# A change to a kernel

A Trainium2 kernel in raw Bass. Each change is traced through the code before it is run; then its result is given, and at the end why.

## The inputs

From the reference program:

~~~python
kernel_name = 'mk_gnn_ffn_d1_gnn_r8_32ab7c'
~~~

The reference program's inputs, by name, type and shape:

~~~text
x: float32 [12500, 256]
src: int32 [212500]
dst: int32 [212500]
L0_gnn_W_layer: float32 [256, 256]
L0_gnn_b_layer: float32 [256]
L0_gnn_w_a1: float32 [1, 256]
L0_gnn_b_a1: float32 [1]
L0_gnn_w_a2: float32 [1, 256]
L0_gnn_b_a2: float32 [1]
L0_ffn_W_gat: float32 [256, 16]
L0_ffn_att_src: float32 [4, 4]
L0_ffn_att_dst: float32 [4, 4]
L0_ffn_b_gat: float32 [16]
L0_ffn_ln_gamma: float32 [16]
L0_ffn_ln_beta: float32 [16]
L0_ffn_W1: float32 [4, 256, 512]
L0_ffn_b1: float32 [4, 512]
L0_ffn_W2: float32 [4, 512, 256]
L0_ffn_b2: float32 [4, 256]
L0_ffn_edge_index: int32 [2, 131072]
~~~

## The kernel

This version passes the check below. Parts that the changes do not touch are left out, as marked.

~~~python
from contextlib import ExitStack, contextmanager
import numpy as np
import concourse.bass as bass
from concourse import mybir
FP32 = mybir.dt.float32
I32 = mybir.dt.int32
BF16 = mybir.dt.bfloat16
ALU = mybir.AluOpType
ACT = mybir.ActivationFunctionType
AX = mybir.AxisListType
P = 128
NODES = 12500
D = 256
TILES = -(-NODES // P)
# ... lines 15 to 24 left out
TAG_FLOAT = float(np.array([TAG], np.int32).view(np.float32)[0])
LOW = (1 << 14) - 1
PAD_ROW = PADDED - 1
GW_IN = 24
ROW = D + 1
# ... lines 30 to 35 left out
        self.steps = U * -(-(self.tiles + TILES - 1) // U)
        self.jj = -(-(self.cols + TILES) // P)
        self.q = self.jj * P
GNN, GATE = Graph(212500), Graph(131072)
# ... lines 40 to 45 stand in the diff
        self.sem, self.base, self.local = sem, start, 0
        self.made = 0
    def add(self, ins, k=1):
        ins.then_inc(self.sem, k)
        return self.pass_by(k)
    def pass_by(self, k=1):
        self.local += k
# ... lines 53 to 55 left out
    def n(self):
        return self.base + self.local
@contextmanager
def loop(eng, count, *tallies):
    starts, made = [t.n for t, _ in tallies], [t.made for t, _ in tallies]
    with eng.Fori(0, count) as i:
        for (t, per), s in zip(tallies, starts):
            t.base, t.local = s + i * per, 0
        yield i
    for (t, per), s, m in zip(tallies, starts, made):
        assert t.made - m == per, (t.made - m, per)
        t.base, t.local, t.made = s + count * per, 0, m + count * per
# ... lines 68 to 70 left out
def turn_buffers():
    c, order = 0, []
    for k in range(1, 11):
        c = (c + k) % 2
    c = (c + 1 + 11) % 2
    for k in range(12, 19):
        c = (c + 1) % 2
        order.append(c)
        c = (c + 1 + (k - 12)) % 2
        order.append(c)
        c = (c + 1 + 10) % 2
    order.append(c)
    return order
def program(nc, a, out, consts):
    ctx = ExitStack()
    with ctx:
        def sb(name, shape, dt=FP32):
            return ctx.enter_context(nc.sbuf_tensor(name, shape, dt))
        def sem(name):
            return ctx.enter_context(nc.semaphore(name))
# ... lines 91 to 93 left out
        stash = dram("stash", (GNN.steps // 8, P, 8, D))
        x1_rows = dram("x1_rows", (PADDED, D))
        xT_tiles = dram("xT_tiles", (TILES, P, 2 * P))
        gate_table = dram("gate_table", (PADDED, GW_IN))
        y_rows = dram("y_rows", (PADDED, EXPERTS * D))
# ... lines 99 to 101 left out
        R1 = sb("R1", [P, GATE.q * GW_IN])
        WK = sb("WK", [P, 17552])
        FK = sb("FK", [P, GATE.q])
        FI = sb("FI", [P, GATE.q])
        S, E, A = WK[:, 0:4112], WK[:, 4112:11792], WK[:, 11792:17552]
        sort_bufs = [S[:, 0:W], S[:, W:2 * W]]
        spare = E[:, 0:1024]
        XR = R1[:, 0:TILES * D].rearrange("p (t d) -> p t d", d=D)
        ACC = R1[:, 0:TILES * 257].rearrange("p (t d) -> p t d", d=257)
        G = R1[:, :].rearrange("p (q w) -> p q w", w=GW_IN)
        KS = A[:, 0:GNN.q]
        GI, SC = A[:, GNN.q:2 * GNN.q], A[:, 2 * GNN.q:3 * GNN.q]
        ident, iota_row = sb("ident", [P, P]), sb("iota_row", [P, P])
        signs, part_id = sb("signs", [P, 8]), sb("part_id", [P, 1])
        stat = sb("stat", [P, TILES, 2])
        rstd, shift = sb("rstd", [P, TILES]), sb("shift", [P, TILES])
        eps = sb("eps", [P, 1])
        att, att_prod = sb("att", [P, 2, HE]), sb("att_prod", [P, 2, HE])
        gate_w = sb("gate_w", [P, 2, GW_IN])
        idx_slots = sb("idx_slots", [P, U], I32)
# ... lines 122 to 127 stand in the diff
        step_blocks = sb("step_blocks", [1, P], I32)
        col, row, carry = sb("col", [P, 2]), sb("row", [1, 2 * P]), sb("carry", [1, P + 1])
        ccol = sb("ccol", [P, 1])
        ps = ctx.enter_context(nc.psum_tensor("ps", [P, 8 * 512], FP32))
        nb = A[:, GNN.q:]
        xn = [nb[:, s * 256:(s + 1) * 256] for s in range(2)]
        xT = [nb[:, 512 + s * 256:768 + s * 256] for s in range(2)]
# ... lines 135 to 144 stand in the diff
        consts_in, w_in = sem("consts_in"), sem("w_in")
        x_in = [sem(f"x_in{c}") for c in range(7)]
# ... lines 147 to 152 stand in the diff
        rows_out = [sem(f"rows_out{s}") for s in range(2)]
        stashed = [sem(f"stashed{h}") for h in range(2)]
        rows_in = [sem(f"rows_in{h}") for h in range(4)]
# ... lines 156 to 184 left out
        NP2 = TILES // 2
# ... lines 186 to 189 left out
        row_bufs = [v.rearrange("p (s w) -> p s w", w=257) for v in
                (S[:, 0:U * 257], E[:, 2048:2048 + U * 257])]
        hot = E[:, 0:U * P].rearrange("p (s n) -> p s n", n=P)
        c_scan = [R1[:, R1_FREE + U * ROW + i * P:R1_FREE + U * ROW + (i + 1) * P] for i in range(8)]
        c_scan += [E[:, 6160 + i * P:6160 + (i + 1) * P] for i in range(8)]
# ... lines 195 to 198 left out
        SEVEN = 7
# ... lines 200 to 205 left out
        w2 = WK[:, 4096:8192].rearrange("p (c d) -> p c d", d=D)
# ... lines 207 to 210 left out
        b1_cols = sb("b1_cols", [P, 16])
        keep, block_rows = FI, f_scan[12]
        last_col, last_row = sb("last_col", [P, 1], I32), sb("last_row", [1, TILES], I32)
        plain_hot = E[:, 0:U * P // 2].bitcast(BF16).rearrange("p (s n) -> p s n", n=P)
        parts = WK[:, 16640:17120].bitcast(BF16).rearrange("p (h s k w) -> p h s k w", h=2, k=3, w=20)
        rest = WK[:, 17120:17440].rearrange("p (h s w) -> p h s w", h=2, w=20)
        def last_sums(eng, kind, i):
            _, lasts = nc.values_load_multi_w_load_instructions(
                last_row[0:1, bass.ds(i * 7, 7)], engines=[kind], min_val=0, max_val=GATE.steps - 1,
                skip_runtime_bounds_check_because="a count of steps minus one, raised to zero at least")
            copy = eng.tensor_copy if kind == mybir.EngineType.DVE else eng.copy
            for s in range(7):
                copy(sums[:, bass.ds(i * 7 + s, 1), :].rearrange("p o w -> p (o w)"),
                     R1[:, bass.ds(lasts[s] * GW_IN, 20)]).then_inc(sums_taken, 1)
        def messages(eng, hd):
            part = G[:, :, hd * 4:hd * 4 + 4]
            return eng.tensor_tensor(part, part, G[:, :, HE + hd:HE + hd + 1].broadcast_to([P, GATE.q, 4]), ALU.mult)
        def tiles_of(first, n):
            return WK[:, first:first + TILES * n].rearrange("p (t n) -> p t n", n=n)
# ... lines 230 to 240 left out
        def _(sp):
            for dst_, src_ in ((ident, consts["ident"]), (iota_row, consts["iota_row"]),
                               (signs, consts["signs"]), (part_id, consts["part_id"])):
                sp.dma_start(dst_[:, :], src_).then_inc(consts_in, 16)
            sp.wait_ge(filled, 4)
            def load_keys(rows, cols, parts):
                n = rows.shape[0] // parts
                r, c = (sort_bufs[i].bitcast(I32) for i in range(2))
                sp.dma_start(r[0:parts, 0:n], rows.rearrange("(p c) -> p c", p=parts)).then_inc(keys_in, 16)
# ... lines 250 to 269 stand in the diff
                    sp.dma_start(table[bass.ds((pair * 2 + s) * P, P), :], lin[s][:, 0:width]).then_inc(rows_out[s], 16)
                    if table is h_table:
                        sp.dma_start(table[bass.ds((pair * 2 + s) * P + PADDED, P), :],
                                     lin[s][:, 1:1 + width]).then_inc(rows_out[s], 16)
            with sp.Fori(0, NP2) as i:
# ... lines 275 to 278 left out
            for w, name in enumerate(("att_src", "att_dst")):
                sp.dma_start(att[:, w, :], a[name].rearrange("h e -> (h e)").partition_broadcast(P)).then_inc(gate_w_in, 16)
            sp.wait_ge(ones_set, 1)
            def rows_back(j, h):
                sp.wait_ge(stashed[h % 2], (2 * j + h // 2 + 1) * 16)
                sp.dma_start(row_bufs[h // 2][:, 8 * (h % 2):8 * (h % 2) + 8, 0:D],
                             stash[bass.ds(4 * j + h, 1)].rearrange("o p s d -> p (o s) d")).then_inc(rows_in[h], 16)
            for h in range(4):
                rows_back(0, h)
            with sp.Fori(1, GNN.steps // 32) as i:
# ... lines 289 to 291 left out
            sp.wait_ge(summed, GNN.steps)
            for s in range(2):
                sp.dma_start(xin[s], x_tiles[:, 7 * s:7 * s + 7, :]).then_inc(residual_in[s], 16)
            with sp.Fori(0, 5) as i:
                for s in range(2):
                    sp.wait_ge(residual_used, 2 * i + s + 1)
                    sp.dma_start(xin[s], x_tiles[:, bass.ds((2 * i + 2 + s) * 7, 7), :]).then_inc(residual_in[s], 16)
# ... lines 299 to 304 left out
            for c in range(7):
                sp.wait_ge(residual_used, 2 * c + 2)
                sp.dma_start(x1_view[:, 14 * c:14 * c + 14, :], ACC[:, 14 * c:14 * c + 14, 0:D]).then_inc(x1_out, 16)
            table_view = gate_table.rearrange("(t p) w -> p t w", p=P)
            with sp.Fori(0, SEVENS // 2) as i:
                for s in range(2):
                    g = 2 * i + s
                    sp.wait_ge(xT7_ready, 4 * g + 4)
                    sp.dma_start(xT_tiles[bass.ds(g * SEVEN, SEVEN), :, :].rearrange("t p n -> p t n"),
# ... lines 314 to 325 left out
            sp.dma_start(b1_cols[:, :], a["b1"].rearrange("e f -> (e f)").rearrange("(c p) -> p c", p=P),
                         allow_slow_non_contiguous=True).then_inc(weights_in, 16)
            sp.dma_start(b2_all.rearrange("p e d -> p (e d)"),
                         a["b2"].rearrange("e d -> (e d)").partition_broadcast(P)).then_inc(weights_in, 16)
            def load_xe(g, s):
                sp.dma_start(xe[:, s].rearrange("p t k n -> p t (k n)"),
                             xT_tiles[bass.ds(g * 2, 2), :, :].rearrange("t p n -> p t n")).then_inc(xe_in[s], 16)
# ... lines 333 to 342 left out
            with sp.Fori(0, GROUPS // 2 - 1) as i:
# ... lines 344 to 355 left out
            sp.dma_start(block_rows, gate_blocks_f[0, :].partition_broadcast(P)).then_inc(gate_in, 16)
            sp.wait_ge(blocks_ready, 3)
            sp.dma_start(last_steps, last_col[0:TILES, :],
                         allow_slow_non_contiguous=True).then_inc(gate_in, 16)
            sp.wait_ge(gate_in, 80)
            sp.dma_start(last_row[:, :], last_steps.rearrange("t o -> o t"),
                         allow_slow_non_contiguous=True).then_inc(gate_in, 16)
            sp.wait_ge(blocks_ready, 4)
            for ap_, name in ((gat_bias, "b_gat"), (gamma, "ln_gamma"), (beta, "ln_beta")):
                sp.dma_start(ap_, a[name].partition_broadcast(P)).then_inc(gates_need, 16)
# ... lines 366 to 369 left out
            def load_mix(g, s, n=MIXED):
                for buf, rows_ in ((yin[s], y_rows), (x1in[s], x1_rows)):
                    sp.dma_start(buf[:, 0:n, :], rows_[bass.ds(g * MIXED * P, n * P), :].rearrange(
# ... lines 373 to 375 left out
            with sp.Fori(1, MIXES // RING) as i:
# ... lines 377 to 382 left out
        def _(pool):
            r, c = (sort_bufs[i].bitcast(I32) for i in range(2))
            pool.memset(zero[:, :], 0.0)
# ... lines 386 to 391 stand in the diff
                                        ).then_inc(landed[s], 16)
            for s in range(2):
                pool.wait_ge(rows_out[s], 32 * NP2)
            def gather_half(i, h, first):
                pool.wait_ge(idx_staged, 2 * i + h + 1)
                if not first:
                    pool.wait_ge(stashed[h], i * 16)
                    pool.wait_ge(scores_kept, 2 * i + h - 1)
                n = bass.ds(2 * i + h, 1) if not first else slice(h, h + 1)
# ... lines 401 to 405 left out
            with pool.Fori(1, GNN.steps // U) as i:
# ... lines 407 to 413 left out
            turns, before = GATE.steps // U, GNN.steps // U
            staged, kept = Tally(idx_staged, 2 + 2 * before), Tally(rows_kept)
            def stage_gate(i, h):
                return staged.add(pool.tensor_copy(idx_slots[:, 8 * h:8 * h + 8],
                                                   FI.bitcast(I32)[:, bass.ds(i * U + 8 * h, 8)]))
            def keep_gate(i, h):
                for s in range(8 * h, 8 * h + 8):
                    pool.wait_ge(landed[s], (i + 1 + before) * 16)
                return kept.add(pool.tensor_copy(G[:, bass.ds(i * U + 8 * h, 8), :], gate_slots[:, 8 * h:8 * h + 8, :]))
# ... lines 423 to 429 left out
            with loop(pool, turns - 1, (staged, 2), (kept, 2)) as i:
# ... lines 431 to 440 left out
            def rest_of(i, h):
                pool.wait_ge(high_ready, 2 * i + h + 1)
                pool.tensor_tensor(rest[:, h], G[:, bass.ds(i * U + 8 * h, 8), 0:20], parts[:, h, :, 0, :],
                                   ALU.subtract).then_inc(rest_ready, 1)
            def low(i, h):
                pool.wait_ge(middle_ready, 2 * i + h + 1)
                pool.tensor_tensor(parts[:, h, :, 2, :], rest[:, h], parts[:, h, :, 1, :],
                                   ALU.subtract).then_inc(low_ready, 1)
            rest_of(0, 0)
            with pool.Fori(0, GATE.steps // U) as i:
                low(i, 0)
                rest_of(i, 1)
                low(i, 1)
# ... lines 454 to 468 stand in the diff
                                      bias=shift[:, bass.ds(t, 1)], scale=rstd[:, bass.ds(t, 1)])
            def norm_x(t, s, first=False):
                if not first:
                    act.wait_ge(xn_turned, t - 1)
                normalise(xn[s], XR, t).then_inc(xn_ready, 1)
            def keep_xT(t, s, first=False):
                act.wait_ge(xn_turned, t + 1)
                if not first:
                    act.wait_ge(lin_ready, t - 1)
                act.copy(xT[s], psT[s]).then_inc(xT_ready, 1)
            def keep_lin(t, s, i=None):
                act.wait_ge(lin_ready, t + 1)
                if i is not None:
                    act.wait_ge(rows_out[s], i * 32)
                act.copy(lin[s], psL[s]).then_inc(lin_copied, 1)
# ... lines 484 to 486 left out
            with act.Fori(1, NP2 - 1) as i:
# ... lines 488 to 492 left out
            keep_lin(TILES - 2, 0, NP2 - 1)
            keep_lin(TILES - 1, 1, NP2 - 1)
            act.wait_ge(idx_ready, 1)
            def stage(i, h):
                act.copy(idx_slots[:, 8 * h:8 * h + 8], GI.bitcast(I32)[:, bass.ds(i * U + 8 * h, 8)]).then_inc(idx_staged, 1)
            def gathered(i):
                for h in range(2):
                    for s in range(8 * h, 8 * h + 8):
                        act.wait_ge(landed[s], (i + 1) * 16)
                    act.dma_start(stash[bass.ds(2 * i + h, 1)].rearrange("o p s d -> p (o s) d"),
                                  first_rows[:, 8 * h:8 * h + 8, 0:D]).then_inc(stashed[h], 16)
                    act.copy(SC[:, bass.ds(i * U + 8 * h, 8)],
                             first_rows[:, 8 * h:8 * h + 8, D]).then_inc(scores_kept, 1)
# ... lines 506 to 522 left out
            act.wait_ge(stat_ready, 2)
            act.activation(rstd[:, :], stat[:, :, 1], ACT.Sqrt, bias=eps[:, :]).then_inc(std_ready, 1)
            act.wait_ge(std_ready, 4)
            def normalise_seven(g, s, first):
                if not first:
                    act.wait_ge(norm_turned, 4 * g - 4)
                for z in range(SEVEN):
                    normalise(norm7[s][:, z * D:(z + 1) * D], ACC, g * SEVEN + z).then_inc(norm_ready, 1)
            def keep_table(g, s, i):
# ... lines 532 to 534 left out
                act.copy(table7[s], ps7[s]).then_inc(table_ready, 1)
# ... lines 536 to 549 left out
            def gelu(n, e, first):
                if not first:
                    act.wait_ge(y_ready, n - 1)
                for f in range(4):
                    act.wait_ge(hid_ready, n * 4 + (f | 1) + 1)
                    act.activation(hidT[:, e % 2, f, :], ps[:, (e % 2) * 1024 + f * 256:(e % 2) * 1024 + (f + 1) * 256],
                                   ACT.Gelu, bias=b1_cols[:, 4 * e + f:4 * e + f + 1]).then_inc(gelu_done, 1)
# ... lines 557 to 565 left out
            def high(i, h, first=False):
                if not first:
                    act.wait_ge(agg_ready, 2 * i + h - 1)
                act.copy(parts[:, h, :, 0, :], G[:, bass.ds(i * U + 8 * h, 8), 0:20]).then_inc(high_ready, 1)
            def middle(i, h):
                act.wait_ge(rest_ready, 2 * i + h + 1)
                act.copy(parts[:, h, :, 1, :], rest[:, h]).then_inc(middle_ready, 1)
            def keep_sums(i, h):
                act.wait_ge(agg_ready, 2 * i + h + 1)
                act.copy(G[:, bass.ds(i * U + 8 * h, 8), 0:20],
# ... lines 576 to 582 left out
            with act.Fori(1, GATE.steps // U) as i:
# ... lines 584 to 591 left out
            with act.Fori(0, TILES // 14) as i:
                last_sums(act, mybir.EngineType.Activation, 2 * i + 1)
            act.wait_ge(exp_ready, CHUNKS + HEADS + 1)
            act.activation(mu, var, ACT.Sqrt, bias=eps[:, :]).then_inc(exp_done, 1)
            act.wait_ge(exp_ready, CHUNKS + HEADS + 2)
            act.activation(gates, scores, ACT.Exp).then_inc(exp_done, 1)
            with act.Fori(0, MIXES // RING) as i:
                for s in range(RING):
                    g = RING * i + s
                    act.wait_ge(fin_ready, MIXED * (g + 1))
                    act.dma_start(out[bass.ds(g * MIXED * P, MIXED * P), :].rearrange("(t p) d -> p t d", p=P),
# ... lines 603 to 609 left out
        def _(dve):
            done, ask = Tally(dve_done), Tally(to_turn)
            def link(ins, tally=None):
                tally = tally or done
                dve.wait_ge(tally.sem, tally.add(ins))
            back = Tally(turned)
            def answer(n=1):
# ... lines 617 to 632 stand in the diff
                link(dve.tensor_tensor(mean, bn[:, :, 1], bn[:, :, 4], ALU.add))
                link(dve.tensor_scalar(mean, mean, 0.5, None, ALU.mult))
                link(dve.tensor_tensor(var_, var_, var_, ALU.mult))
                link(dve.tensor_tensor(bn[:, :, 2], bn[:, :, 2], bn[:, :, 5], ALU.add))
                link(dve.tensor_scalar(bn[:, :, 2], bn[:, :, 2], 1.0 / D, None, ALU.mult))
                link(dve.scalar_tensor_tensor(var_, var_, 0.25, bn[:, :, 2], ALU.mult, ALU.add))
            def scales(std_count):
# ... lines 640 to 652 stand in the diff
                r, c = (sort_bufs[i].bitcast(I32) for i in range(2))
                link(dve.tensor_scalar(c[0:parts, 0:n], c[0:parts, 0:n], 1, None, ALU.add))
                link(dve.tensor_scalar(r, r, 14, TAG, ALU.logical_shift_left, ALU.bitwise_or))
                link(dve.tensor_tensor(r, r, c, ALU.bitwise_or))
                def stage(j, tally=None):
                    (lo, hi), (olo, ohi) = halves(sort_bufs[cur[0]], j), halves(sort_bufs[1 - cur[0]], j)
                    done.add(dve.tensor_tensor(olo, lo, hi, ALU.min))
                    link(dve.tensor_tensor(ohi, lo, hi, ALU.max), tally)
                    cur[0] = 1 - cur[0]
                def directed_stage(j, k):
# ... lines 663 to 665 left out
                    for d in range(2):
                        lo, hi = va[:, :, d, :, 0, :], va[:, :, d, :, 1, :]
                        done.add(dve.tensor_tensor(vb[:, :, d, :, d, :], lo, hi, ALU.min))
                        done.add(dve.tensor_tensor(vb[:, :, d, :, 1 - d, :], lo, hi, ALU.max))
                    dve.wait_ge(dve_done, done.n)
                    cur[0] = 1 - cur[0]
                def flip(k, tally=None):
                    link(dve.tensor_scalar(sort_bufs[1 - cur[0]], sort_bufs[cur[0]], signs[:, k - 11:k - 10],
                                           None, ALU.mult), tally)
                    cur[0] = 1 - cur[0]
# ... lines 676 to 681 stand in the diff
                for k in range(12, 19):
                    flip(k, ask)
                    m = k - 12
                    for h in range(2):
                        answer()
                        lo, hi = halves(ps[:, h * 1024:(h + 1) * 1024], m)
                        olo, ohi = halves(sort_bufs[1 - cur[0]][:, h * 1024:(h + 1) * 1024], m)
                        sv = spare[:, h * 512:(h + 1) * 512].rearrange("p (x l) -> p x l", l=1 << m)
                        link(dve.tensor_copy(sv, hi))
                        done.add(dve.tensor_tensor(olo, lo, sv, ALU.min))
                        link(dve.tensor_tensor(ohi, lo, sv, ALU.max), ask if m == 0 and h else None)
# ... lines 693 to 698 left out
                    done.add(dve.tensor_tensor(o[:, 0:1024], ps[:, 0:1024], spare, ALU.min))
# ... lines 700 to 704 left out
            def spread(g, keys):
# ... lines 706 to 709 left out
                bufs = [E[:, i * g.q:(i + 1) * g.q].bitcast(I32) for i in range(4)]
                cu, at = keys.bitcast(I32), -1
                for bit in range(6, -1, -1):
# ... lines 713 to 720 left out
                    if not bit:
                        link(dve.tensor_copy(o[:, 0:by], new[:, 0:by]))
                    link(dve.tensor_tensor(o[:, by:], new[:, by:], moving[:, :-by], ALU.bitwise_or))
# ... lines 724 to 730 stand in the diff
                e0, e1, e2 = (scratch[:, i * g.q:(i + 1) * g.q].bitcast(I32) for i in range(3))
                link(dve.tensor_scalar(e0, k_int, LOW, None, ALU.bitwise_and))
                link(dve.tensor_scalar(e1, k_int, 14, LOW, ALU.logical_shift_right, ALU.bitwise_and))
                link(dve.tensor_scalar(e2, e0, 0, None, ALU.is_equal))
                link(dve.tensor_scalar(e1, e1, 1 + PADDED if g is GNN else 1, None, ALU.add))
                link(dve.tensor_tensor(e1, e1, e2, ALU.mult))
                link(dve.tensor_tensor(e0, e0, e1, ALU.add))
                last(dve.tensor_scalar(dest.bitcast(I32), e0, -1, 0, ALU.add, ALU.max))
            for s in range(2):
                dve.wait_ge(rows_out[s], 32 * NP2)
            gather_index(GNN, KS, GI, E, lambda ins: ins.then_inc(idx_ready, 1))
            link(dve.memset(SC[:, GNN.steps:], 0.0))
# ... lines 743 to 747 left out
            sort(GATE)
            spread(GATE, FK[:, :])
            gather_index(GATE, FK[:, :], FI[:, :], E, link)
            dve.wait_ge(gate_w_in, 48)
            for w in range(2):
                link(dve.tensor_tensor(att_prod[:, :, :], gate_w[:, :, 0:HE], att[:, w:w + 1, :].broadcast_to([P, 2, HE]), ALU.mult))
                link(dve.tensor_reduce(gate_w[:, :, HE + 4 * w:HE + 4 * w + 4],
                                       att_prod[:, :, :].rearrange("p k (h e) -> p k h e", e=EXPERTS), AX.X, ALU.add))
            dve.engine_nop().then_inc(gate_w_ready, 1)
# ... lines 757 to 759 left out
            def seg_scan(res, d0, d1, op0, op1, neutral, reverse=False, state=None, effect=None):
# ... lines 761 to 763 left out
                link(dve.tensor_reduce(col[:, 1:2], d0, AX.X, ALU.min) if effect is None else
# ... lines 765 to 769 left out
                if state is None:
# ... lines 771 to 803 left out
            def attention(slope, head_v, edge, reset, nhead, reset_next, a_dst_in, a_src_in,
# ... lines 805 to 826 left out
                dve.tensor_tensor(t1, mb, mf, ALU.subtract).then_inc(exp_ready, 1)
# ... lines 828 to 832 left out
            dve.engine_nop().then_inc(ones_set, 1)
            done.add(dve.memset(R1[:, 0:TILES * 257], 0.0))
            done.add(dve.memset(state[:, :], 0.0))
            dve.wait_ge(dve_done, done.n)
# ... lines 837 to 839 left out
            def chunk_weights(c, kept):
# ... lines 841 to 885 left out
                dve.wait_ge(dve_done, done.n)
# ... lines 887 to 919 left out
            def residual(i, s):
# ... lines 921 to 925 left out
                dve.wait_ge(dve_done, done.n)
# ... lines 927 to 935 left out
            dve.wait_ge(dve_done, done.n)
            statistics()
            dve.engine_nop().then_inc(stat_ready, 1)
            scales(3)
            def keep_turned(g, s, i):
# ... lines 941 to 943 left out
                for b in range(4):
                    dve.wait_ge(norm_turned, 4 * g + b + 1)
                    part = slice(512 * b, min(512 * b + 512, SEVEN * D))
                    dve.tensor_copy(xT7[s][:, part], ps[:, part]).then_inc(xT7_ready, 1)
# ... lines 948 to 982 left out
            dve.wait_ge(dve_done, done.n)
# ... lines 984 to 987 left out
            dve.engine_nop().then_inc(blocks_ready, 1)
# ... lines 989 to 994 left out
            dve.engine_nop().then_inc(blocks_ready, 1)
# ... lines 996 to 999 left out
            for hd in range(HEADS):
# ... lines 1001 to 1009 left out
                dve.engine_nop().then_inc(head_weights, 1)
            messages(dve, HEADS - 1).then_inc(messages_ready, 1)
            dve.wait_ge(messages_ready, HEADS)
            dve.engine_nop().then_inc(blocks_ready, 1)
# ... lines 1014 to 1018 left out
            dve.engine_nop().then_inc(agg_done, 2)
# ... lines 1020 to 1031 left out
            dve.wait_ge(dve_done, done.n)
            dve.engine_nop().then_inc(running_sums, 1)
# ... lines 1034 to 1036 left out
            dve.engine_nop().then_inc(blocks_ready, 1)
# ... lines 1038 to 1068 left out
            mu4 = mu.rearrange("p (t o) -> p t o", o=1).broadcast_to([P, TILES, EXPERTS])
            dve.tensor_tensor(scores, scores, mu4, ALU.subtract).then_inc(exp_ready, 1)
# ... lines 1071 to 1077 left out
            def mix(g, s, n, tiles=MIXED):
                dve.wait_ge(fin_in[s], 32 * n)
                before = {}
                for e in range(EXPERTS):
                    for z in range(tiles):
                        if e:
                            dve.wait_ge(dve_done, before[z])
                        o = dve.scalar_tensor_tensor(x1in[s][:, z, :], yin[s][:, z, e * D:(e + 1) * D],
                                                     gates[:, bass.ds(g * MIXED + z, 1), e:e + 1].rearrange("p o e -> p (o e)"),
                                                     x1in[s][:, z, :], ALU.mult, ALU.add)
                        if e < EXPERTS - 1:
                            before[z] = done.add(o)
                        else:
                            fins.add(o)
            with loop(dve, MIXES // RING, (done, RING * 12), (fins, RING * MIXED)) as i:
# ... lines 1093 to 1096 left out
        def _(pe):
            asked = Tally(to_turn)
            def asked_for():
# ... lines 1100 to 1116 stand in the diff
                pe.wait_ge(xn_ready, t + 1)
                if not first:
                    pe.wait_ge(xT_ready, t - 1)
                for k in range(2):
                    ins = pe.transpose(psT[s][:, k * P:(k + 1) * P], xn[s][:, k * P:(k + 1) * P], ident[:, :])
                ins.then_inc(xn_turned, 1)
            def project_x(t, s, first=False):
                pe.wait_ge(xT_ready, t + 1)
                if not first:
# ... lines 1126 to 1148 stand in the diff
                for j in range(g.jj):
                    ins = pe.transpose(ps[:, j * P:(j + 1) * P], v[:, j, :], ident[:, :])
                ins.then_inc(turned, 1)
            def turn_back(source, g):
                asked_for()
                for j in range(g.jj):
                    ins = pe.transpose(ps[:, j * P:(j + 1) * P], source[:, j * P:(j + 1) * P], ident[:, :])
                ins.then_inc(turned, 1)
# ... lines 1157 to 1160 left out
            def carry_back(first):
                asked_for()
                pe.matmul(ps[:, 0:1], carry[0:1, first:first + P], ident[0:1, 0:1],
# ... lines 1164 to 1166 left out
                pe.transpose(ps[0:1, 0:P], col[:, 0:1], ident[:, :]).then_inc(turned, 1)
                carry_back(0)
            def attention_turns():
# ... lines 1170 to 1176 stand in the diff
                pe.transpose(ps[:, 0:P], c_keys, ident[:, :])
                pe.transpose(ps[:, 512:512 + P], c_scores, ident[:, :]).then_inc(turned, 1)
                carries(); carry_back(0)
# ... lines 1180 to 1182 left out
                pe.matmul(ps[:, 512:514], ones_row[:, :], joined[:, :], start=True, stop=True).then_inc(turned, 1)
                with pe.Fori(0, turns) as i:
# ... lines 1185 to 1192 left out
            with loop(pe, CHUNKS - 1, (asked, CHUNK_ASKS)) as c:
# ... lines 1194 to 1196 left out
            pe.wait_ge(added, GNN.steps + 8)
            def turn_seven(g, s, first):
                for z in range(SEVEN):
                    if not first and z % 2 == 0:
                        pe.wait_ge(xT7_ready, 4 * g - 4 + z // 2 + 1)
                    pe.wait_ge(norm_ready, g * SEVEN + z + 1)
                    for k in range(2):
                        part = slice(z * D + k * P, z * D + (k + 1) * P)
                        ins = pe.transpose(ps[:, part], norm7[s][:, part], ident[:, :])
                    if z % 2 or z == SEVEN - 1:
                        ins.then_inc(norm_turned, 1)
            def project_seven(g, s, first):
                pe.wait_ge(xT7_ready, 4 * g + 4)
                if not first:
                    pe.wait_ge(table_ready, g - 1)
                for z in range(SEVEN):
                    for k in range(2):
                        ins = pe.matmul(ps7[s][:, z * GW_IN:(z + 1) * GW_IN],
                                        xT7[s][:, z * D + k * P:z * D + (k + 1) * P], gate_w[:, k, :],
                                        start=k == 0, stop=k == 1)
                ins.then_inc(table_summed, 1)
# ... lines 1218 to 1231 left out
            def hidden(n, e, s, first):
                for f in range(4):
                    if not first:
                        pe.wait_ge(gelu_done, (n - 2) * 4 + (f | 1) + 1)
                    for k in range(2):
                        ins = pe.matmul(ps[:, (e % 2) * 1024 + f * 256:(e % 2) * 1024 + (f + 1) * 256],
                                        w1[:, k, e * HID + f * P:e * HID + (f + 1) * P],
                                        xe[:, s, :, k, :], start=k == 0, stop=k == 1)
                    ins.then_inc(hid_ready, 1)
            def outputs(n, e, first):
# ... lines 1242 to 1244 left out
                for t in range(2):
                    for f in range(4):
                        ins = pe.matmul(ps[:, 2048 + e * 512 + t * 256:2048 + e * 512 + (t + 1) * 256],
                                        hidT[:, e % 2, f, t * P:(t + 1) * P], w2[:, 4 * e + f, :],
                                        start=f == 0, stop=f == 3)
                ins.then_inc(y_ready, 1)
# ... lines 1251 to 1274 left out
            with pe.Fori(0, GATE.steps // U) as i:
                for h in range(2):
                    pe.wait_ge(hot_ready, GNN.steps + 2 * i + h + 1)
                    pe.wait_ge(low_ready, 2 * i + h + 1)
                    pe.wait_ge(agg_done, 2 * i + h + 1)
                    for s in range(8):
                        for k in range(3):
                            ins = pe.matmul(ps[:, h * 512 + s * 20:h * 512 + (s + 1) * 20],
                                            plain_hot[:, 8 * h + s, :], parts[:, h, s, k, :],
                                            start=k == 0, stop=k == 2)
                    ins.then_inc(agg_ready, 1)
def shape_constants():
    part = np.arange(P)
# ... lines 1288 to 1314 left out
~~~

## The check

Each version is built for the chip and then run in the instruction-level simulator with its race detector on. The run must end, and the outputs must be finite and agree with the reference within bounds. A version can fail by a data race, a semaphore race, a deadlock, NaN or inf, wrong values, a read of memory that it has not written, or a refusal by the build. The simulator fills memory that was never written with NaN and refuses most reads of bytes that still belong to an earlier tile. The race detector takes semaphore waits and drains, with what follows from them, as order. Queue order serves between TensorE's matmuls and transposes, except in the row-tile case below; on another engine it does not order a compute instruction's write after an earlier compute instruction's read, whatever the distance. It also counts as data races, when nothing orders them, two engines on one PSUM bank and 32-partition quadrant, reads included; two matmuls from different row tiles of one tiling mode into one bank and quadrant; and two Pool instructions in which different Q7 cores both read or both write the same 16 partitions, the cores being counted from each operand's start partition. A wait on an engine's compute instruction covers its earlier compute instructions. Most reads of SBUF or PSUM bytes last written under another tensor's name are refused, padding included.

## Change 1, to the kernel above

~~~diff
--- before.py
+++ after.py
@@ -40,6 +40,7 @@
 CHUNKS = -(-GNN.steps // P)
 LAST_STEPS = GNN.steps - (CHUNKS - 1) * P
 CHUNK_ASKS, CHUNK_DONE = 10, 62
+PAIRS_FIRST, PAIRS_BETWEEN = 14, 4
 EXP_FIRST, EXP_EVERY, EXP_MEANWHILE = 36, 6, 13
 class Tally:
     def __init__(self, sem, start=0):
@@ -122,6 +123,8 @@
         waited, zero = sb("waited", [P, 2 * GNN.steps // U]), sb("zero", [P, 1])
         effects = sb("effects", [P, 3])
         ones_row = sb("ones_row", [1, P])
+        ones_bf = sb("ones_bf", [3, P], BF16)
+        bias_pick = sb("bias_pick", [3, 3])
         state = sb("state", [1, 4])
         joined, factor = sb("joined", [1, 2]), sb("factor", [P, 4])
         joined_block = sb("joined_block", [1, 1], I32)
@@ -135,10 +138,12 @@
         lin = [nb[:, 1024 + s * 258:1024 + (s + 1) * 258] for s in range(2)]
         w_nat = nb[:, 1540:2052].rearrange("p (k d) -> p k d", k=2)
         wa = nb[:, 2052:2056].rearrange("p (k w) -> p k w", k=2)
-        bcol = nb[:, 2056:2058]
-        ba = nb[0:1, 2058:2060]
+        bcol = nb[:, 2056:2062].rearrange("p (k r) -> p k r", k=2)
+        ba = nb[0:3, 2062:2064]
         proj = nb[:, 2400:2916].rearrange("p (k n) -> p k n", k=2)
-        bias_row = nb[0:1, 2916:3174]
+        bias_row = nb[0:3, 2916:3174]
+        bias_cut = [E[0:3, 1700 + i * 129:1700 + (i + 1) * 129].bitcast(BF16) for i in range(4)]
+        bias_parts = bias_cut[3]
         bn = E[:, 1024:1024 + 6 * TILES].rearrange("p (t s) -> p t s", s=6)
         psT = [ps[:, 2048 + s * 512:2048 + s * 512 + 256] for s in range(2)]
         psL = [ps[:, 3072 + s * 512:3072 + s * 512 + 258] for s in range(2)]
@@ -147,6 +152,7 @@
         filled, keys_in = sem("filled"), sem("keys_in")
         dve_done, to_turn, turned = sem("dve_done"), sem("to_turn"), sem("turned")
         stat_ready, std_ready = sem("stat_ready"), sem("std_ready")
+        bias_spread = sem("bias_spread")
         prep_turned, prep_copied, proj_ready = sem("prep_turned"), sem("prep_copied"), sem("proj_ready")
         xn_ready, xn_turned, xT_ready = sem("xn_ready"), sem("xn_turned"), sem("xT_ready")
         lin_ready, lin_copied = sem("lin_ready"), sem("lin_copied")
@@ -250,20 +256,20 @@
                 sp.dma_start(c[0:parts, 0:n], cols.rearrange("(p c) -> p c", p=parts)).then_inc(keys_in, 16)
                 sp.dma_start(r[0:HEADER_PARTS, n:n + HEADERS], consts["headers"]).then_inc(keys_in, 16)
             load_keys(a["src"], a["dst"], HEADER_PARTS)
+            sp.dma_start(w_nat, a["W_layer"].rearrange("(k p) d -> p k d", p=P)).then_inc(w_in, 16)
+            for i, name in enumerate(("w_a2", "w_a1")):
+                sp.dma_start(wa[:, :, i], a[name][0, :].rearrange("(k p) -> p k", p=P),
+                         allow_slow_non_contiguous=True).then_inc(w_in, 16)
+            sp.dma_start(bcol[:, :, 0], a["b_layer"].rearrange("(k p) -> p k", p=P),
+                         allow_slow_non_contiguous=True).then_inc(w_in, 16)
+            sp.dma_start(bias_row[:, 0:D], a["b_layer"].partition_broadcast(3)).then_inc(w_in, 16)
+            for i, name in enumerate(("b_a2", "b_a1")):
+                sp.dma_start(ba[:, i:i + 1], a[name].partition_broadcast(3)).then_inc(w_in, 16)
             x_tiles = a["x"][0:(TILES - 1) * P, :].rearrange("(t p) d -> p t d", p=P)
             for c in range(7):
                 n = 14 if c < 6 else 13
                 sp.dma_start(XR[:, 14 * c:14 * c + n, :], x_tiles[:, 14 * c:14 * c + n, :]).then_inc(x_in[c], 16)
             sp.dma_start(XR[0:LAST, TILES - 1, :], a["x"][(TILES - 1) * P:, :]).then_inc(x_in[6], 16)
-            sp.dma_start(w_nat, a["W_layer"].rearrange("(k p) d -> p k d", p=P)).then_inc(w_in, 16)
-            for i, name in enumerate(("w_a2", "w_a1")):
-                sp.dma_start(wa[:, :, i], a[name][0, :].rearrange("(k p) -> p k", p=P),
-                         allow_slow_non_contiguous=True).then_inc(w_in, 16)
-            sp.dma_start(bcol, a["b_layer"].rearrange("(k p) -> p k", p=P),
-                         allow_slow_non_contiguous=True).then_inc(w_in, 16)
-            sp.dma_start(bias_row[0:1, 0:D], a["b_layer"].rearrange("(o n) -> o n", o=1)).then_inc(w_in, 16)
-            for i, name in enumerate(("b_a2", "b_a1")):
-                sp.dma_start(ba[:, i:i + 1], a[name].rearrange("(o n) -> o n", o=1)).then_inc(w_in, 16)
             def rows(table, width, base, pair):
                 for s in range(2):
                     sp.wait_ge(lin_copied, base + pair * 2 + s + 1)
@@ -386,6 +392,8 @@
             pool.memset(r, PAD_ROW).then_inc(filled, 1)
             pool.memset(c, 0).then_inc(filled, 1)
             pool.memset(XR[:, TILES - 1, :], 0.0).then_inc(filled, 2)
+            pool.wait_ge(w_in, 16 * 7)
+            pool.tensor_copy(bcol[:, :, 1:3], bcol[:, :, 0:1].broadcast_to([P, 2, 2])).then_inc(bias_spread, 1)
             def gather(s, table, dest):
                 pool.indirect_dma_start(dest, None, table,
                                         bass.IndirectOffsetOnAxis(ap=idx_slots[:, s:s + 1], axis=0)
@@ -454,15 +462,15 @@
                 rest_of(i + 1, 0)
         @block.scalar
         def _(act):
-            act.wait_ge(stat_ready, 1)
-            act.activation(rstd[:, :], stat[:, :, 1], ACT.Sqrt, bias=eps[:, :]).then_inc(std_ready, 1)
             for k in range(4):
                 act.wait_ge(prep_turned, 4)
                 act.copy(proj[:, k % 2, (k // 2) * P:(k // 2 + 1) * P], ps[:, 2048 + k * P:2048 + (k + 1) * P]).then_inc(prep_copied, 1)
             act.wait_ge(prep_turned, 5)
             for kd in range(2):
                 act.copy(proj[:, kd, D:D + 2], ps[:, 2560 + 2 * kd:2562 + 2 * kd]).then_inc(prep_copied, 1)
-            act.copy(bias_row[0:1, D:D + 2], ps[0:1, 3072:3074]).then_inc(prep_copied, 1)
+            act.copy(bias_row[:, D:D + 2], ps[0:3, 3072:3074]).then_inc(prep_copied, 1)
+            act.wait_ge(stat_ready, 1)
+            act.activation(rstd[:, :], stat[:, :, 1], ACT.Sqrt, bias=eps[:, :]).then_inc(std_ready, 1)
             act.wait_ge(std_ready, 2)
             def normalise(dest, src, t):
                 return act.activation(dest, src[:, bass.ds(t, 1), 0:D].rearrange("p o d -> p (o d)"), ACT.Identity,
@@ -617,16 +625,11 @@
                 dve.wait_ge(turned, back.pass_by(n))
             dve.memset(eps[:, :], EPS).then_inc(dve_done, 1)
             dve.memset(ones_row[:, :], 1.0).then_inc(dve_done, 1)
-            done.local = 2
+            dve.memset(ones_bf[:, :], 1.0).then_inc(dve_done, 1)
+            done.local = 3
             dve.wait_ge(consts_in, 64)
-            for c in range(7):
-                dve.wait_ge(x_in[c], 16 if c < 6 else 32)
-                with loop(dve, 2, (done, 7)) as i:
-                    for s in range(7):
-                        t = 14 * c + 7 * i + s
-                        done.add(dve.bn_stats(bn[:, bass.ds(t, 1), :].rearrange("p o s -> p (o s)"),
-                                              XR[:, bass.ds(t, 1), :].rearrange("p o d -> p (o d)")))
-            dve.wait_ge(dve_done, done.n)
+            for k in range(3):
+                done.add(dve.tensor_scalar(bias_pick[:, k:k + 1], part_id[0:3, :], float(k), None, ALU.is_equal))
             def statistics():
                 mean, var_ = stat[:, :, 0], stat[:, :, 1]
                 link(dve.tensor_tensor(var_, bn[:, :, 1], bn[:, :, 4], ALU.subtract))
@@ -640,13 +643,31 @@
                 dve.wait_ge(std_ready, std_count)
                 link(dve.reciprocal(rstd[:, :], rstd[:, :]))
                 dve.scalar_tensor_tensor(shift[:, :], stat[:, :, 0], -1.0, rstd[:, :], ALU.mult, ALU.mult).then_inc(std_ready, 1)
-            statistics()
-            dve.engine_nop().then_inc(stat_ready, 1)
-            scales(1)
-            dve.wait_ge(prep_copied, 7)
-            dve.wait_ge(w_in, 16 * 7)
-            dve.tensor_add(bias_row[0:1, D:D + 2], bias_row[0:1, D:D + 2], ba).then_inc(proj_ready, 1)
-            def sort(g):
+            def node_statistics():
+                for c in range(7):
+                    dve.wait_ge(x_in[c], 16 if c < 6 else 32)
+                    with loop(dve, 2, (done, 7)) as i:
+                        for s in range(7):
+                            t = 14 * c + 7 * i + s
+                            done.add(dve.bn_stats(bn[:, bass.ds(t, 1), :].rearrange("p o s -> p (o s)"),
+                                                  XR[:, bass.ds(t, 1), :].rearrange("p o d -> p (o d)")))
+                dve.wait_ge(dve_done, done.n)
+                statistics()
+                dve.engine_nop().then_inc(stat_ready, 1)
+                dve.wait_ge(prep_copied, 7)
+                dve.wait_ge(w_in, 16 * 7)
+                link(dve.tensor_add(bias_row[:, D:D + 2], bias_row[:, D:D + 2], ba))
+                hi, mid, lo, picked = bias_cut
+                for part in (hi, mid):
+                    link(dve.tensor_copy(part, bias_row))
+                    link(dve.tensor_tensor(bias_row, bias_row, part, ALU.subtract))
+                link(dve.tensor_copy(lo, bias_row))
+                for k, part in enumerate((hi, mid, lo)):
+                    link(dve.tensor_scalar(part, part, bias_pick[:, k:k + 1], None, ALU.mult))
+                link(dve.tensor_tensor(mid, mid, lo, ALU.add))
+                dve.tensor_tensor(picked, mid, hi, ALU.add).then_inc(proj_ready, 1)
+                scales(1)
+            def sort(g, after_seven=None):
                 cur = [0]
                 n = g.edges // (HEADER_PARTS if g is GNN else P)
                 parts = HEADER_PARTS if g is GNN else P
@@ -676,6 +697,8 @@
                 for k in range(1, 11):
                     for j in range(k - 1, -1, -1):
                         directed_stage(j, k)
+                    if k == 7 and after_seven is not None:
+                        after_seven()
                 flip(11)
                 for j in range(10, -1, -1):
                     stage(j)
@@ -724,7 +747,7 @@
                     cu = o
             dve.wait_ge(filled, 4)
             dve.wait_ge(keys_in, 48)
-            sort(GNN)
+            sort(GNN, node_statistics)
             spread(GNN, KS)
             def gather_index(g, keys, dest, scratch, last):
                 k_int = keys.bitcast(I32)
@@ -1100,17 +1123,18 @@
                 pe.wait_ge(to_turn, asked.pass_by())
             pe.wait_ge(consts_in, 64)
             pe.wait_ge(w_in, 16 * 7)
-            pe.wait_ge(dve_done, 2)
+            pe.wait_ge(dve_done, 3)
             for k in range(4):
                 kd, kn = k % 2, k // 2
                 pe.transpose(ps[:, 2048 + k * P:2048 + (k + 1) * P], w_nat[:, kn, kd * P:(kd + 1) * P],
                              ident[:, :]).then_inc(prep_turned, 1)
+            pe.wait_ge(bias_spread, 1)
             for kd in range(2):
                 for kn in range(2):
                     pe.matmul(ps[:, 2560 + 2 * kd:2562 + 2 * kd], w_nat[:, kn, kd * P:(kd + 1) * P], wa[:, kn, :],
                               start=kn == 0, stop=kn == 1)
             for kn in range(2):
-                ins = pe.matmul(ps[0:1, 3072:3074], bcol[:, kn:kn + 1], wa[:, kn, :], start=kn == 0, stop=kn == 1)
+                ins = pe.matmul(ps[0:3, 3072:3074], bcol[:, kn, :], wa[:, kn, :], start=kn == 0, stop=kn == 1)
             ins.then_inc(prep_turned, 1)
             pe.wait_ge(proj_ready, 1)
             def turn_x(t, s, first=False):
@@ -1126,23 +1150,27 @@
                     pe.wait_ge(lin_copied, t - 1)
                 for k in range(2):
                     pe.matmul(psL[s], xT[s][:, k * P:(k + 1) * P], proj[:, k, :], start=k == 0, stop=False)
-                pe.matmul(psL[s], ones_row[:, :], bias_row[:, :], start=False, stop=True).then_inc(lin_ready, 1)
+                pe.matmul(psL[s], ones_bf[:, :], bias_parts, start=False, stop=True).then_inc(lin_ready, 1)
+            def project_pairs(first, last):
+                for i in range(first, last):
+                    for s in range(2):
+                        turn_x(2 * i + 1 + s, 1 - s)
+                        project_x(2 * i + s, s)
             turn_x(0, 0, True); turn_x(1, 1, True)
             project_x(0, 0, True); turn_x(2, 0); project_x(1, 1, True)
-            with pe.Fori(1, NP2 - 1) as i:
+            with pe.Fori(1, PAIRS_FIRST) as i:
                 for s in range(2):
                     turn_x(2 * i + 1 + s, 1 - s)
                     project_x(2 * i + s, s)
-            turn_x(TILES - 1, 1)
-            project_x(TILES - 2, 0)
-            project_x(TILES - 1, 1)
-            def sort_turns():
-                for c in turn_buffers():
+            def sort_turns(between=0):
+                for n, c in enumerate(turn_buffers()):
                     asked_for()
                     for i in range(16):
                         ins = pe.transpose(ps[:, i * P:(i + 1) * P], sort_bufs[c][:, i * P:(i + 1) * P], ident[:, :])
                         if i in (7, 15):
                             ins.then_inc(turned, 1)
+                    if between and n % 2 and n // 2 < 7:
+                        project_pairs(PAIRS_FIRST + n // 2 * between, PAIRS_FIRST + (n // 2 + 1) * between)
             def turn(source, g):
                 asked_for()
                 v = source.rearrange("p (k j) -> p j k", j=g.jj)
@@ -1170,7 +1198,11 @@
                 carries(); carry_back(0)
                 carries(); carry_back(0)
                 carries(); carry_back(1)
-            sort_turns()
+            sort_turns(PAIRS_BETWEEN)
+            project_pairs(PAIRS_FIRST + 7 * PAIRS_BETWEEN, NP2 - 1)
+            turn_x(TILES - 1, 1)
+            project_x(TILES - 2, 0)
+            project_x(TILES - 1, 1)
             sort_turns()
             def chunk(c, turns):
                 asked_for()
~~~

### Trace

1. Hunks in diff order.
   - Constants: `PAIRS_FIRST, PAIRS_BETWEEN = 14, 4`.
   - New SBUF: `ones_bf` [3,128] bf16, `bias_pick` [3,3].
   - Layout: `bcol` becomes [P,2,3], `ba` and `bias_row` take 3 partitions, and `bias_cut` is four bf16 views in `E[0:3, 1700:2216]`, the fourth named `bias_parts`.
   - New semaphore `bias_spread`.
   - SP: the seven `w_in` loads go before the `x_in` loads, and biases are broadcast to 3 partitions.
   - Pool: waits for `w_in`, then copies `bcol` column 0 into columns 1:3.
   - ACT: the preparation copies go before the `stat_ready` Sqrt.
   - DVE: memset of `ones_bf`, three `bias_pick` writes; statistics and the bias split move into `node_statistics`, called after k == 7 of the GNN sort.
   - PE: `wait_ge(dve_done, 3)`, `bias_spread`, an M=3 bias product, a bf16 bias matmul, and projection pairs interleaved with the sort's turns.

2. Layout of `nb`. `bcol` is 2056:2062, `ba` 2062:2064, `proj` 2400:2916 and `bias_row` 2916:3174. `w_nat` ends at 2052 and `wa` at 2056, so nothing overlaps. Each `bias_cut` view is 129 fp32 words, which is 258 bf16 elements, matching the 258 columns of `bias_row`.

3. Loads. The count is w_nat 1 + wa 2 + bcol 1 + bias_row 1 + ba 2 = 7, so `16 * 7` means all have landed. Columns 0:D of `bias_row` come from the DMA on three partitions; D:D+2 come from ACT out of `ps[0:3, 3072:3074]`. The whole row is written before DVE reads it, after `prep_copied` 7 and `w_in` 112.

4. Could the start-up deadlock? Pool needs only `w_in` after its memsets. PE needs `bias_spread` and `dve_done` 3, which DVE's first three memsets give. ACT needs `prep_turned` 4 then 5: four transposes and one matmul give 5. ACT's seven copies give `prep_copied` 7. DVE increments `stat_ready` before waiting on `prep_copied`; ACT reaches its Sqrt after the copies. DVE increments `proj_ready` before `scales(1)`. No cycle appears.

5. `dve_done` order: the wait at 3 could be met by later increments only if an earlier instruction were unfinished. The first three increments are the memsets, and a wait on an engine's compute instruction covers its earlier compute instructions. `bias_pick` writes are counted through `done.add`, and `link` waits on the running total long before `node_statistics` reads them.

6. Bias split arithmetic. hi = bf16(b), the remainder goes to mid, then lo. Masks keep hi on partition 0, mid on 1, lo on 2, so `picked` holds one part per partition exactly. `ones_bf` [3,128] contracts over three rows into fp32 PSUM, giving hi+mid+lo. The precision is about 24 bits. Both matmul operands are bf16. The last link is `mid + lo`, and `picked` carries `proj_ready`, on which PE waits.

7. PSUM. The sort turns use columns 0:2048, banks 0 to 3. `psT` is in banks 4 and 5 and `psL` in 6 and 7. The preparation's reads of banks 4 to 6 by ACT finish before `proj_ready`. Interleaved projections therefore share no bank with DVE's sort reads.

8. Pair coverage. `turn_buffers` gives 7 * 2 + 1 = 15 entries, n = 0..14. The Fori does pairs 1..13. Odd n = 1, 3, ..., 13 give n // 2 = 0..6: first 14..17, middle (n=7) 26..29, last 38..41. Afterwards `project_pairs(42, 48)` does 42..47, then tiles 96 and 97. All 98 tiles are covered once.

9. Do interleaved waits close a cycle with the sort? A PE pair waits on `xn_ready`, `xT_ready` and `lin_copied`, all from ACT. ACT waits on `rows_out` from SP, and SP on `lin_copied`. DVE is needed for `stat_ready`, `proj_ready` and `std_ready` 2, given inside the sort before its first ask. No cycle.

10. Lifetime of buffers in E, during the sort. `spare` is `E[:, 0:1024]`, `bn` is 1024:1612, `bias_cut` starts at 1700. The sort's printed lines leave 1700:2216 alone.

11. Lifetime after the sort. `bias_parts` is `E[0:3, 2087:2216]`, and every `project_x` up to tile 97 reads it: `pe.matmul(psL[s], ones_bf[:, :], bias_parts, ...)`. DVE follows `sort(GNN, node_statistics)` with `spread(GNN, KS)`, whose buffers are `E[:, i * g.q:(i + 1) * g.q]` for i in 0..3. E is 7680 wide and A is 5760; `SC` ends at 3 * q, so q is at most 1920. By size: 1661 edge tiles plus 98 gives at least 14 blocks, so q is 1792 or 1920. Either way the second buffer (from 1792 or 1920) covers 2087:2216 on all partitions, including 0:3.

12. Is that write held until PE has finished? PE releases DVE's last answer at n = 14 through `turned`. Only afterwards does PE issue pairs 42..47 and tiles 96, 97, fourteen bias reads. DVE's next printed wait tied to the projections is `dve.wait_ge(rows_out[s], 32 * NP2)`, after `spread(GNN, KS)` and in front of `gather_index`. That wait protects `GI`, which overlays `nb`, where the bias row formerly lived; it comes too late for E. PE has no turn between its two `sort_turns` calls apart from projections, so `spread` asks nothing of PE. Lines 700-704, 706-709 and 713-720 are left out; the verdict takes no wait from them, and the old layout had no PE reader in E at that time to need one.

13. Timing of that conflict. `spread` makes seven bit passes over buffers of q columns. The `moving` and `new` results must go through these four buffers, so the second is written early, while PE still has 14 tiles of transposes and projections gated by ACT. The overlap is likely real, not merely formal; clobbered bias parts would also spoil lin rows. The unordered read and write comes first.

14. Remaining places. `bias_pick` as a [3,1] fp32 pointer scalar on bf16 data is allowed: the Trainium skill's Vector engine page says that a scalar operand is read at its own dtype. The Pool copy touches only columns 1:3 of `bcol` and is fenced by `bias_spread`. Moving ACT's Sqrt after the copies changes no wait count.

15. Weighing: start-up, counts, PSUM and arithmetic close. The reuse of `E[0:3, 2087:2216]` by `spread` against PE's late bias reads stays open, since `rows_out` is waited for only afterwards. The forecast is a data race between the DVE writes in `spread(GNN, KS)` and PE's reads of `bias_parts`; wrong values would be its consequence.

Verdict before the run: it fails with a data race (chance of passing: 10 in 100).

### Result

The version failed with a data race.

~~~text
RaceCondition: Single-core race (core 0)
WRITE(WK) without proper synchronization with prior op READ(WK) which is PE instruction #692, but this WRITE is only synchronized with PE instructions through #672.
Prior Instruction I-9671 :  PE Matmult out=[dt.float32@ps_set+3584:[[4096, 128], [1, 258]]] in=[dt.bfloat16@WK_set+12398:[[35104, 3], [1, 258]], dt.bfloat16@ones_bf_set:[[128, 3], [1, 128]]] start_tensor_calc=False stop_tensor_calc=True tile_size=(32, 128) tile_position=(0, 0)  update:S[lin_ready]++1
Current Instruction I-3691 : DVE TensorTensor wait:S[dve_done]>=608 out=[dt.int32@WK_set+6032:[[17552, 128], [1, 1920]]] in=[dt.int32@WK_set+11792:[[17552, 128], [1, 1920]], dt.int32@WK_set+4112:[[17552, 128], [1, 1920]]] op=AluOpType.bitwise_and  update:S[dve_done]++1
~~~

## Trying a fix

Steps 11 and 12 found it. PE's read at bf16 element 12398 is word 6199, `E[:, 2087]`; DVE's bitwise_and writes from word 6032, `E[:, 1920]`, 1920 columns. `bias_parts` must live past `spread`; `bias_row`, dead after the cut, already lies under the `rows_out` wait.

~~~diff
--- before.py
+++ after.py
@@ -143,6 +143,6 @@
         proj = nb[:, 2400:2916].rearrange("p (k n) -> p k n", k=2)
         bias_row = nb[0:3, 2916:3174]
-        bias_cut = [E[0:3, 1700 + i * 129:1700 + (i + 1) * 129].bitcast(BF16) for i in range(4)]
-        bias_parts = bias_cut[3]
+        bias_cut = [E[0:3, 1700 + i * 129:1700 + (i + 1) * 129].bitcast(BF16) for i in range(3)]
+        bias_parts = nb[0:3, 2916:3045].bitcast(BF16)
         bn = E[:, 1024:1024 + 6 * TILES].rearrange("p (t s) -> p t s", s=6)
         psT = [ps[:, 2048 + s * 512:2048 + s * 512 + 256] for s in range(2)]
@@ -658,5 +658,5 @@
                 dve.wait_ge(w_in, 16 * 7)
                 link(dve.tensor_add(bias_row[:, D:D + 2], bias_row[:, D:D + 2], ba))
-                hi, mid, lo, picked = bias_cut
+                hi, mid, lo = bias_cut
                 for part in (hi, mid):
                     link(dve.tensor_copy(part, bias_row))
@@ -666,5 +666,5 @@
                     link(dve.tensor_scalar(part, part, bias_pick[:, k:k + 1], None, ALU.mult))
                 link(dve.tensor_tensor(mid, mid, lo, ALU.add))
-                dve.tensor_tensor(picked, mid, hi, ALU.add).then_inc(proj_ready, 1)
+                dve.tensor_tensor(bias_parts, mid, hi, ALU.add).then_inc(proj_ready, 1)
                 scales(1)
             def sort(g, after_seven=None):
~~~

`spread` writes E and likely `KS`, neither of which holds `nb[0:3, 2916:3045]`; `SC` covers it only after the `rows_out` waits, which follow the last bias matmul. The linked copy to `lo` ends the reads of `bias_row` before its first 129 words are replaced. No space and no count changes. The remaining risk is a second fault in the overlap of projection and sort that the first race hid. Chance of passing: 86 in 100.

The patched version passed the check.

The pass confirms that `bias_parts` at `nb[0:3, 2916:3045]` clears the reported race and that no second fault showed; the patched version was not run on a chip. The patch cures the fault: the operand leaves the scratch, no wait is added, and the interleaved projections and the bf16 split stay. It gives up only half of the fp32 `bias_row`, already dead. That `spread` writes `KS` was marked likely, from left-out lines.

## Why change 1 failed

The deciding rule is the check's: a read by one engine and a later write of the same bytes by another need an order from semaphore waits or drains. A handshake that ended before the last reads were issued gives none.

Before the change PE read `bias_row` itself, in the part of `nb` under `SC`. The printed later writes to `SC` follow DVE's wait on `rows_out`, which through `lin_copied` and `lin_ready` comes after the last bias matmul.

A chip would be exposed too: the Trainium skill's architecture page calls unsynchronised concurrent access a real hazard, and sort keys could replace bias parts. Not run.

The trace in hindsight. The forecast was right. Steps 11 and 12 decided it.

Step 13 is false in "PE still has 14 tiles of transposes and projections". Fourteen projections remain (tiles 84 to 97), but only thirteen tiles are transposed (85 to 97), since pair 41 already turned tile 84. Step 12 is imprecise about the bias row: it lies in the part of `nb` under `SC` and not under `GI`, and in the failing version it is still there; only PE's bias operand moved to E. Step 14 is loose where the Pool copy "touches only columns 1:3": it writes only those and also reads column 0, which is safe after the wait on `w_in`.

Step 11 left q at 1792 or 1920; the message settles 1920. Steps 11 to 13 rested partly on left-out lines of the sort and `spread`. The message settles that they hold no wait ordering this pair, and that the second buffer is written directly. The trace named no second fault, and the patched version showed none.

To carry over. When a change interleaves one engine's work with another's phase and places an operand in shared scratch, find the operand's last reader. Then check that the scratch's next writer, under any view, is ordered after that reader by waits, directly or through other engines, and not merely after the last handshake of the phase.
